# A change to a kernel

A Trainium2 kernel in Tile for eight cores. Each change is traced through the code before it is run; then its result is given, and at the end why.

## The inputs

From the reference program:

~~~python
kernel_name = 'mk_seq_postln_d1_jaxref_r4_2cc779'
~~~

The reference program's inputs, by name, type and shape, before any split over the cores:

~~~text
L0_attn_hidden_states: bfloat16 [4, 1024, 256]
L0_attn_in_proj_w: bfloat16 [1024, 256]
L0_attn_conv_w: bfloat16 [512, 1, 4]
L0_attn_conv_b: bfloat16 [512]
L0_attn_x_proj_w: bfloat16 [48, 512]
L0_attn_dt_proj_w: bfloat16 [512, 16]
L0_attn_dt_proj_b: bfloat16 [512]
L0_attn_A_log: bfloat16 [512, 16]
L0_attn_D: bfloat16 [512]
L0_attn_out_proj_w: bfloat16 [256, 512]
L0_ffn_w1: bfloat16 [256, 1024]
L0_ffn_b1: bfloat16 [1024]
L0_ffn_w2: bfloat16 [1024, 256]
L0_ffn_b2: bfloat16 [256]
~~~

## The kernel

This version passes the check below.

~~~python
import math
from contextlib import ExitStack
import concourse.bass as bass
from concourse import mybir
from concourse.libnrt import (
    PhysicalAddress,
    get_dma_mask_from_physical,
    logical_to_physical_core_id,
)
from concourse.kernels.custom_comms.operand import DstId, remote_transfer
F32 = mybir.dt.float32
BF16 = mybir.dt.bfloat16
F32R = mybir.dt.float32r
ACT = mybir.ActivationFunctionType
ALU = mybir.AluOpType
POOL = mybir.EngineType.Pool
CHUNKS = [(0, 512), (512, 256), (768, 256)]
FRONT = [(0, 512), (512, 512)]
P = 128
N = 16
EPS = 1e-5
def input_shard_spec():
    ax = ("core_a", "core_b")
    return {
        "L0_attn_hidden_states": (ax, None, None),
        "L0_attn_dt_proj_w": ("hbm", None),
        "L0_attn_dt_proj_b": ("hbm",),
        "L0_attn_A_log": ("hbm", None),
        "L0_attn_D": ("hbm",),
    }
def kernel(tc, ins, outs):
    nc = tc.nc
    out = outs[0]
    hs = ins["L0_attn_hidden_states"]
    w_in = ins["L0_attn_in_proj_w"]
    w_xp = ins["L0_attn_x_proj_w"]
    w_conv = ins["L0_attn_conv_w"]
    b_conv = ins["L0_attn_conv_b"]
    w_out = ins["L0_attn_out_proj_w"]
    with ExitStack() as st:
        cp = st.enter_context(tc.sbuf_pool(name="const", bufs=1))
        wk = st.enter_context(tc.sbuf_pool(name="work", bufs=2))
        dp = st.enter_context(tc.tile_pool(name="scratch", bufs=1, space=bass.MemoryType.DRAM))
        ps = st.enter_context(tc.psum_pool(name="ps", bufs=2))
        yr = [cp.tile([P, 2, 2, L // 2], BF16, name=f"yr{c}") for c, (_, L) in enumerate(CHUNKS)]
        fin = [dp.tile([8, P, L // 256, 256], BF16, name=f"fin{c}") for c, (_, L) in enumerate(CHUNKS)]
        st.enter_context(tc.manual_schedule())
        def rows(ap, start, n):
            return ap[bass.ds(start, n), :].rearrange("(t p) m -> p t m", p=P)
        hsn = cp.tile([P, 8, 256], BF16, name="hsn")
        wi = cp.tile([P, 6, 256], BF16, name="wi")
        cw = cp.tile([P, 4, 4], BF16, name="cw")
        cb = cp.tile([P, 4], BF16, name="cb")
        xp = cp.tile([48, 512], BF16, name="xp")
        dtw = cp.tile([P, 2, 16], BF16, name="dtw")
        dtb = cp.tile([P, 2], BF16, name="dtb")
        alog = cp.tile([P, 2, N], BF16, name="alog")
        dd = cp.tile([P, 2], BF16, name="dd")
        wo = cp.tile([P, 2, 512], BF16, name="wo")
        w1 = cp.tile([P, 2, 1024], BF16, name="w1")
        w2 = cp.tile([P, 8, 256], BF16, name="w2")
        b1 = cp.tile([P, 1024], BF16, name="b1")
        b2 = cp.tile([P, 256], BF16, name="b2")
        hres = [cp.tile([P, L // 256, 256], BF16, name=f"hres{c}") for c, (_, L) in enumerate(CHUNKS)]
        def load_hs(j0, nb):
            nc.sync.dma_start(
                out=hsn[:, j0 : j0 + nb, :],
                in_=hs[0, j0 * P : (j0 + nb) * P, :].rearrange("(j p) m -> p j m", p=P),
            )
        cwf = w_conv[:, :, :].rearrange("d o k -> d (o k)")
        cbf = b_conv[:].rearrange("(d o) -> d o", o=1)
        load_hs(0, 4)
        nc.scalar.dma_start(out=wi[:, 0:2, :], in_=rows(w_in, 0, 256))
        nc.sync.dma_start(out=wi[:, 2:4, :], in_=rows(w_in, 256, 256))
        nc.sync.dma_start(out=alog[:], in_=ins["L0_attn_A_log"][:, :].rearrange("(t p) n -> p t n", p=P))
        nc.scalar.dma_start(out=cw[:], in_=cwf.rearrange("(t p) k -> p t k", p=P))
        nc.sync.dma_start(out=xp[:], in_=w_xp[:, :])
        nc.scalar.dma_start(out=cb[:].unsqueeze(2), in_=cbf.rearrange("(t p) k -> p t k", p=P))
        nc.sync.dma_start(out=dtw[:], in_=ins["L0_attn_dt_proj_w"][:, :].rearrange("(t p) r -> p t r", p=P))
        nc.sync.dma_start(out=dtb[:].unsqueeze(2), in_=ins["L0_attn_dt_proj_b"][:].rearrange("(t p o) -> p t o", p=P, o=1))
        load_hs(4, 4)
        nc.sync.dma_start(out=dd[:].unsqueeze(2), in_=ins["L0_attn_D"][:].rearrange("(t p o) -> p t o", p=P, o=1))
        h_sp = nc.sync.partition_id() % 2
        nc.sync.dma_start(out=wi[:, 4:6, :], in_=rows(w_in, 512 + h_sp * 256, 256))
        def load_late():
            nc.sync.dma_start(out=wo[:], in_=w_out[:, :].rearrange("(t p) d -> p t d", p=P))
            for c, (t0, L) in enumerate(CHUNKS):
                nc.sync.dma_start(
                    out=hres[c][:],
                    in_=hs[0, bass.ds(t0 + h_sp * (L // 2), L // 2), :].rearrange("(p j) m -> p j m", p=P),
                )
            nc.sync.dma_start(out=w1[:], in_=ins["L0_ffn_w1"][:, :].rearrange("(t p) w -> p t w", p=P))
            nc.sync.dma_start(out=b1[0:1, :], in_=ins["L0_ffn_b1"][:].rearrange("(o w) -> o w", o=1))
            nc.sync.dma_start(out=w2[:], in_=ins["L0_ffn_w2"][:, :].rearrange("(t p) m -> p t m", p=P))
            nc.sync.dma_start(out=b2[0:1, :], in_=ins["L0_ffn_b2"][:].rearrange("(o w) -> o w", o=1))
        ident = cp.tile([P, P], BF16, name="ident")
        nc.gpsimd.memset(ident[:], 1.0)
        nc.gpsimd.affine_select(
            out=ident[:], in_=ident[:], compare_op=ALU.is_equal, fill=0.0, base=0, pattern=[[-1, P]], channel_multiplier=1
        )
        ones = cp.tile([P, P], BF16, name="ones")
        mhalf = cp.tile([P, 2], F32, name="mhalf")
        nc.gpsimd.memset(mhalf[:], -0.5)
        warm = cp.tile([1, 8], F32, name="warm")
        nc.gpsimd.memset(warm[:], 0.5)
        def table(func):
            w = wk.tile([1, 8], F32, name="warmo", bufs=1)
            nc.scalar.activation(out=w[:], in_=warm[:], func=func)
        def diag(out_ap, vec_ap, k):
            nc.gpsimd.affine_select(
                out=out_ap,
                in_=vec_ap.unsqueeze(2).to_broadcast([P, k, P]),
                compare_op=ALU.is_equal,
                fill=0.0,
                base=0,
                pattern=[[0, k], [-1, P]],
                channel_multiplier=1,
            )
        V, A, G = nc.vector, nc.scalar, nc.gpsimd
        NDA = 8
        da_buf = [cp.tile([P, 1024], F32, name=f"da{i}") for i in range(NDA)]
        for t in da_buf:
            nc.gpsimd.memset(t[:].rearrange("p (g l) -> p g l", l=256)[:, :, 0:1], 0.0)
        xs = cp.tile([P, 4, 1024 + 3], F32R, name="xs")
        nc.gpsimd.memset(xs[:, :, 0:3].bitcast(F32), 0.0)
        xpT = cp.tile([P, 4, 64], F32R, name="xpT")
        nc.gpsimd.memset(xpT[:, :, 16:32].bitcast(F32), 0.0)
        dcw = cp.tile([P, 16, P], F32R, name="dcw")
        diag(dcw[:, 4:8, :], cw[:, 1, :], 4)
        cwf32 = cp.tile([P, 4], F32, name="cwf32")
        nc.gpsimd.tensor_copy(out=cwf32[:], in_=cw[:, 0, :])
        cbf32 = cp.tile([P, 4], F32, name="cbf32")
        nc.gpsimd.tensor_copy(out=cbf32[:], in_=cb[:])
        diag(dcw[:, 8:16, :], cw[:, 2:4, :].rearrange("p t k -> p (t k)"), 8)
        aneg = cp.tile([P, 2, N], F32, name="aneg")
        dtb2 = cp.tile([P, 2], F32, name="dtb2")
        nc.gpsimd.tensor_scalar(out=dtb2[:], in0=dtb[:], scalar1=2.0, scalar2=None, op0=ALU.mult)
        dgd = cp.tile([P, 2, P], F32R, name="dgd")
        diag(dgd[:], dd[:], 2)
        diag(dcw[:, 0:4, :], cw[:, 0, :], 4)
        def mm_tile(shape, dt=F32):
            return ps.tile(shape, dt, name="mm", tag="mm", bufs=2)
        def big_tile(shape, dt=F32):
            return ps.tile(shape, dt, name="b", tag="b", bufs=2)
        def y_tile(d, shape, dt=F32):
            return ps.tile(shape, dt, name=f"y{d}", tag=f"y{d}", bufs=1)
        zero = cp.tile([P, P], BF16, name="zero")
        nc.vector.memset(zero[:], 0.0)
        nc.vector.memset(ones[:], 1.0)
        nc.vector.memset(b1[:], 0.0)
        nc.vector.memset(b2[:], 0.0)
        own_v = nc.vector.partition_id() % 2 * 2
        wsrc = zero[:, 0:P]
        wp = y_tile(0, [P, P])
        for _ in range(24):
            nc.tensor.matmul(wp[:], lhsT=wsrc, rhs=wsrc, start=True, stop=True)
        def fill(n, tile_fn):
            t = tile_fn([P, P])
            for _ in range(n):
                nc.tensor.matmul(t[:], lhsT=wsrc, rhs=wsrc, start=True, stop=True)
        def copy(eng, out, in_):
            if eng is nc.scalar:
                eng.copy(out=out, in_=in_)
            else:
                eng.tensor_copy(out=out, in_=in_)
        nc.scalar.activation(out=aneg[:], in_=alog[:], func=ACT.Exp)
        nc.gpsimd.tensor_scalar(out=aneg[:], in0=aneg[:], scalar1=-1.0, scalar2=None, op0=ALU.mult)
        hsT = cp.tile([P, 2, 1024], BF16, name="hsT")
        wiT = cp.tile([P, 2, 768], BF16, name="wiT")
        u = cp.tile([P, 4, 1024], F32R, name="u")
        sz = cp.tile([P, 2, 1024], BF16, name="sz")
        dtwT = cp.tile([16, 2, P], F32R, name="dtwT")
        delta = cp.tile([P, 2, 1024], F32, name="delta")
        duT = cp.tile([P, 8, 256], BF16, name="duT")
        bT = cp.tile([P, 8, N], BF16, name="bT")
        cdram = dp.tile([N, 1024], BF16, name="cdram")
        cbc = [cp.tile([P, N, L], BF16, name=f"cbc{L}") for L in (512, 256)]
        cbc.append(cbc[0][:].rearrange("p n (h l) -> p (n h) l", h=2)[:, 0:N, :])
        def t_hs(j0, nb, tile_fn, eng):
            if eng is not None:
                pts = [mm_tile([P, nb * P], BF16), big_tile([P, nb * P], BF16)]
                for m in range(2):
                    for j in range(nb):
                        nc.tensor.transpose(pts[m][:, j * P : (j + 1) * P], hsn[:, j0 + j, m * P : (m + 1) * P], ident[:])
                for m in range(2):
                    copy((A, V)[m], hsT[:, m, j0 * P : (j0 + nb) * P], pts[m][:])
                return
            pt = tile_fn([P, 2, nb * P], BF16)
            for m in range(2):
                for j in range(nb):
                    nc.tensor.transpose(pt[:, m, j * P : (j + 1) * P], hsn[:, j0 + j, m * P : (m + 1) * P], ident[:])
            return lambda e: copy(e, hsT[:, :, j0 * P : (j0 + nb) * P], pt[:])
        def t_wi(i0, eng):
            pt = mm_tile([P, 2, 256], BF16)
            for m in range(2):
                for i in range(2):
                    nc.tensor.transpose(pt[:, m, i * P : (i + 1) * P], wi[:, i0 + i, m * P : (m + 1) * P], ident[:])
            if eng is None:
                return lambda e: copy(e, wiT[:, :, i0 * P : (i0 + 2) * P], pt[:])
            copy(eng, wiT[:, :, i0 * P : (i0 + 2) * P], pt[:])
        def x_mm(pt, i, t0, L):
            for m in range(2):
                nc.tensor.matmul(pt, lhsT=wiT[:, m, i * P : (i + 1) * P], rhs=hsT[:, m, t0 : t0 + L], start=(m == 0), stop=(m == 1))
        def xpair(k, t0, L, eng):
            pt = mm_tile([P, 2, L])
            for i in range(2):
                for m in range(2):
                    nc.tensor.matmul(
                        pt[:, i, :], lhsT=wiT[:, m, (2 * k + i) * P : (2 * k + i + 1) * P], rhs=hsT[:, m, t0 : t0 + L],
                        start=(m == 0 and i == 0), stop=(m == 1), skip_group_check=True,
                    )
            copy(eng, xs[:, 2 * k : 2 * k + 2, 3 + t0 : 3 + t0 + L], pt[:])
        def zpair(t0, L):
            pt = mm_tile([P, 2, L])
            for i in range(2):
                for m in range(2):
                    nc.tensor.matmul(
                        pt[:, i, :], lhsT=wiT[:, m, (4 + i) * P : (5 + i) * P], rhs=hsT[:, m, t0 : t0 + L],
                        start=(m == 0 and i == 0), stop=(m == 1), skip_group_check=True,
                    )
            nc.scalar.activation(out=sz[:, :, t0 : t0 + L], in_=pt[:], func=ACT.Silu)
        pending = []
        def x_part(i, t0, L, tile_fn, eng, later=False):
            pt = tile_fn([P, L])
            x_mm(pt[:], i, t0, L)
            pending.append((eng, xs[:, i, 3 + t0 : 3 + t0 + L], pt))
            if not later:
                evac()
        def evac():
            eng, dst, pt = pending.pop(0)
            copy(eng, dst, pt[:])
        def conv_mm(pt, i, t0, L):
            for k in range(4):
                nc.tensor.matmul(pt, lhsT=dcw[:, i * 4 + k, :], rhs=xs[:, i, t0 + k : t0 + k + L], start=(k == 0), stop=(k == 3))
        def conv_act(pt, i, t0, L):
            nc.scalar.activation(out=u[:, i, t0 : t0 + L], in_=pt, func=ACT.Silu, bias=cbf32[:, i : i + 1], scale=1.0)
        def conv(i, t0, L, tile_fn=mm_tile):
            pt = tile_fn([P, L])
            conv_mm(pt[:], i, t0, L)
            conv_act(pt[:], i, t0, L)
        def conv_raw(i, t0, L):
            pt = mm_tile([P, L])
            conv_mm(pt[:], i, t0, L)
            nc.scalar.activation(out=u[:, i, t0 : t0 + L], in_=pt[:], func=ACT.Identity, bias=cbf32[:, i : i + 1])
        def silu_u(t0, L):
            nc.scalar.activation(out=u[:, :, t0 : t0 + L], in_=u[:, :, t0 : t0 + L].bitcast(F32), func=ACT.Silu)
        def z_raw(i, t0, L):
            pt = mm_tile([P, L])
            for m in range(2):
                nc.tensor.matmul(pt[:], lhsT=wiT[:, m, (4 + i) * P : (5 + i) * P], rhs=hsT[:, m, t0 : t0 + L], start=(m == 0), stop=(m == 1))
            nc.scalar.copy(out=sz[:, i, t0 : t0 + L], in_=pt[:])
        def silu_z(t0, L):
            nc.scalar.activation(out=sz[:, :, t0 : t0 + L], in_=sz[:, :, t0 : t0 + L], func=ACT.Silu)
        def z_part(i, t0, L):
            pt = mm_tile([P, L])
            for m in range(2):
                nc.tensor.matmul(pt[:], lhsT=wiT[:, m, (4 + i) * P : (5 + i) * P], rhs=hsT[:, m, t0 : t0 + L], start=(m == 0), stop=(m == 1))
            nc.scalar.activation(out=sz[:, i, t0 : t0 + L], in_=pt[:], func=ACT.Silu)
        xd_t = {}
        xdb_t = {}
        bt_p = {}
        dut_p = {}
        du_t = {}
        def xdbl(c, eng):
            t0, L = FRONT[c]
            pd = mm_tile([64, L])
            for k in range(4):
                nc.tensor.matmul(pd[:], lhsT=xpT[:, k, :], rhs=u[:, k, t0 : t0 + L], start=(k == 0), stop=(k == 3))
            xd = wk.tile([64, 512], BF16, name="xd", bufs=1)
            xdt = wk.tile([16, 512], F32R, name="xdt", bufs=1)
            copy(eng, xdt[:, 0:L], pd[0:16, :])
            xdb_t[c] = (pd, xd)
            xd_t[c] = xdt
        def xd_part(c, eng):
            t0, L = FRONT[c]
            pd, xd = xdb_t[c]
            copy(eng, xd[32:64, 0:L], pd[32:64, :])
            nc.sync.dma_start(out=cdram[:, t0 : t0 + L], in_=xd[48:64, 0:L])
            for k in range(3):
                if t0 <= CHUNKS[k][0] < t0 + L and k < 2:
                    load_cbc(k)
        def load_cbc(k):
            t0, L = CHUNKS[k]
            for q in range(4):
                nc.sync.dma_start(
                    out=cbc[k][:, q * 4 : (q + 1) * 4, :],
                    in_=cdram[q * 4 : (q + 1) * 4, t0 : t0 + L].partition_broadcast(P),
                )
        def bt_part(c, tile_fn=mm_tile):
            t0, L = FRONT[c]
            j0, nb = t0 // P, L // P
            pb = tile_fn([P, nb, N], BF16)
            for j in range(nb):
                nc.tensor.transpose(pb[:, j, :], xdb_t[c][1][32:48, j * P : (j + 1) * P], ident[32:48, 32:48])
            bt_p[c] = pb
        def bt_evac(c, eng):
            t0, L = FRONT[c]
            j0, nb = t0 // P, L // P
            copy(eng, bT[:, j0 : j0 + nb, :], bt_p[c][:])
        def dt_part(c, d):
            t0, L = FRONT[c]
            pv = mm_tile([P, L])
            nc.tensor.matmul(pv[:], lhsT=dtwT[:, d, :], rhs=xd_t[c][:, 0:L], start=True, stop=True)
            nc.scalar.activation(out=delta[:, d, t0 : t0 + L], in_=pv[:], func=ACT.Softplus, bias=dtb2[:, d : d + 1])
        def du_part(c, d):
            t0, L = FRONT[c]
            if d == 0:
                du_t[c] = wk.tile([P, 2, 512], BF16, name="du", bufs=1)
            nc.vector.tensor_tensor(
                out=du_t[c][:, d, 0:L], in0=delta[:, d, t0 : t0 + L], in1=u[:, bass.ds(own_v + d, 1), t0 : t0 + L].bitcast(F32).rearrange("p o l -> p (o l)"), op=ALU.mult
            )
        def dut_part(c, d):
            t0, L = FRONT[c]
            j0, nb = t0 // P, L // P
            pt = mm_tile([P, nb, P], BF16)
            for j in range(nb):
                nc.tensor.transpose(pt[:, j, :], du_t[c][:, d, j * P : (j + 1) * P], ident[:])
            dut_p[c, d] = pt
        def dut_evac(c, d, eng=V):
            t0, L = FRONT[c]
            j0, nb = t0 // P, L // P
            copy(eng, duT[:, j0 : j0 + nb, d * P : (d + 1) * P], dut_p[c, d][:])
        RING = 12
        ring = cp.tile([P, RING, 1024], BF16, name="ring")
        slots = []
        first = []
        for c, (_, L) in enumerate(CHUNKS):
            first.append(len(slots))
            for q in range(N * L // 1024):
                for d in range(2):
                    slots.append((c, q, d))
        NS = len(slots)
        da_t, db_t, b_t, pr_t, carry_t, a0_t, y_t = {}, {}, {}, {}, {}, {}, {}
        def EXP(s):
            if s >= NS:
                return
            c, q, d = slots[s]
            t0, L = CHUNKS[c]
            g = 1024 // L
            da = da_buf[s % NDA]
            da = da[:].rearrange("p (g l) -> p g l", l=L)
            da_t[s] = da
            for j in range(g):
                n = q * g + j
                nc.scalar.activation(out=da[:, j, 1:L], in_=delta[:, d, t0 + 1 : t0 + L], func=ACT.Exp, scale=aneg[:, d, n : n + 1])
        def DB(s):
            if s >= NS:
                return
            c, q, d = slots[s]
            if d:
                return
            t0, L = CHUNKS[c]
            j0, nb, g = t0 // P, L // P, 1024 // L
            db = wk.tile([P, g, nb, P], BF16, name="db", tag="db", bufs=3)
            nc.gpsimd.affine_select(
                out=db[:].rearrange("p g j t -> p (g j) t"),
                in_=bT[:, j0 : j0 + nb, q * g : (q + 1) * g].rearrange("p j g -> p g j").unsqueeze(3).to_broadcast([P, g, nb, P]),
                compare_op=ALU.is_equal, fill=0.0, base=0,
                pattern=[[0, g], [0, nb], [-1, P]], channel_multiplier=1,
            )
            db_t[c, q] = db
        def A0(c):
            t0, _ = CHUNKS[c]
            a0 = wk.tile([P, 2, N], F32, name="a0")
            carry_t[c] = wk.tile([P, 2, N], BF16, name="carry")
            a0_t[c] = a0
            for d in range(2):
                nc.scalar.activation(out=a0[:, d, :], in_=aneg[:, d, :], func=ACT.Exp, scale=delta[:, d, t0 : t0 + 1])
        def CARRY(c, k, eng=G):
            Lp = CHUNKS[c - 1][1]
            g = 1024 // Lp
            w = 8 // g
            r0 = (first[c - 1] + k * w) % RING
            last = ring[:, r0 : r0 + w, :].rearrange("p (q d) (j l) -> p d q j l", d=2, l=Lp)[:, :, :, :, Lp - 1]
            eng.tensor_tensor(
                out=carry_t[c][:, :, k * 4 : (k + 1) * 4].rearrange("p d (q j) -> p d q j", j=g),
                in0=a0_t[c][:, :, k * 4 : (k + 1) * 4].rearrange("p d (q j) -> p d q j", j=g),
                in1=last,
                op=ALU.mult,
            )
        def BMM(s):
            if s >= NS:
                return
            c, q, d = slots[s]
            t0, L = CHUNKS[c]
            j0, nb, g = t0 // P, L // P, 1024 // L
            b = big_tile([P, 1024])
            b_t[s] = b
            for j in range(g):
                for k in range(nb):
                    col = j * L + k * P
                    nc.tensor.matmul(
                        b[:, col : col + P], lhsT=duT[:, j0 + k, d * P : (d + 1) * P], rhs=db_t[c, q][:, j, k, :],
                        start=(col % 512 == 0), stop=(c == 0 and (col + P) % 512 == 0), skip_group_check=True,
                    )
            if c > 0:
                per = 512 // L
                bv = b[:].rearrange("p (j l) -> p j l", l=L)
                n0 = q * g
                for bk in range(2):
                    nc.tensor.matmul(
                        bv[:, bk * per : (bk + 1) * per, 0], lhsT=ident[:], rhs=carry_t[c][:, d, n0 + bk * per : n0 + (bk + 1) * per],
                        start=False, stop=True, skip_group_check=True,
                    )
        def hview(s):
            return ring[:, s % RING, :]
        def SCAN(s):
            da = da_t[s].rearrange("p g l -> p (g l)")
            parts = ((0, 512), (512, 1024)) if s == 0 else ((0, 1024),)
            for i, j in parts:
                nc.vector.tensor_tensor_scan(
                    out=hview(s)[:, i:j], data0=da[:, i:j], data1=b_t[s][:, i:j], initial=0.0, op0=ALU.mult, op1=ALU.add
                )
            if first[1] - NDA <= s < first[1]:
                nc.vector.memset(da_buf[s % NDA][:].rearrange("p (g l) -> p g l", l=512)[:, :, 256:257], 0.0)
        def CM(s, eng):
            c, q, d = slots[s]
            L = CHUNKS[c][1]
            g = 1024 // L
            pr = wk.tile([P, g, L], BF16, name="pr", tag="pr", bufs=3)
            pr_t[s] = pr
            eng.tensor_tensor(
                out=pr[:].rearrange("p g l -> p (g l)"), in0=hview(s), in1=cbc[c][:, q * g : (q + 1) * g, :].rearrange("p g l -> p (g l)"), op=ALU.mult
            )
        def YS(s):
            c, q, d = slots[s]
            t0, L = CHUNKS[c]
            g = 1024 // L
            joint = L == 256
            if q == 0 and (d == 0 or not joint):
                if joint:
                    y = y_tile(0 if c == 1 else 1, [P, 2, L])
                    y_t[c, 0], y_t[c, 1] = y[:, 0, :], y[:, 1, :]
                    y_t[c] = y
                else:
                    y_t[c, d] = y_tile(d, [P, L])[:]
            y = y_t[c, d]
            if "own" not in hold:
                hold["own"] = nc.tensor.partition_id() % 2 * 2
            own_t = hold["own"]
            if q == 0:
                nc.tensor.matmul(
                    y, lhsT=dgd[:, d, :], rhs=u[:, bass.ds(own_t + d, 1), t0 : t0 + L].rearrange("p o l -> p (o l)"), start=(d == 0 or not joint), stop=False, skip_group_check=True
                )
            for k in range(WARM.get(s, 0)):
                nc.tensor.matmul(y[:, 0:P], lhsT=wsrc, rhs=wsrc, start=False, stop=False, skip_group_check=True)
            for j in range(g):
                nc.tensor.matmul(
                    y, lhsT=ident[:], rhs=pr_t[s][:, j, :], start=False, stop=(q == N // g - 1 and j == g - 1), skip_group_check=True
                )
        hold = {}
        def t_hs_start():
            hold["hs"] = t_hs(4, 4, mm_tile, None)
        def t_wi_start():
            hold["wi"] = t_wi(4, None)
        L0 = CHUNKS[0][1]
        t_wi(0, V)
        t_hs(0, 4, mm_tile, V)
        t_wi(2, V)
        table(ACT.Silu)
        def b_tile(shape, dt=F32):
            return big_tile(shape, dt)
        def y0_tile(shape, dt=F32):
            return y_tile(0, shape, dt)
        def y1_tile(shape, dt=F32):
            return y_tile(1, shape, dt)
        wt = y0_tile([P, 448], BF16)
        xpp = wt[:, 0:192].rearrange("p (k c) -> p k c", k=4)
        dtp = wt[0:16, 192:448].rearrange("p (k c) -> p k c", k=2)
        for k in range(4):
            nc.tensor.transpose(xpp[:, k, :], xp[:, k * P : (k + 1) * P], ident[0:48, 0:48])
        for k in range(2):
            nc.tensor.transpose(dtp[:, k, :], dtw[:, k, :], ident[:])
        nc.vector.tensor_copy(out=xpT[:, :, 0:16], in_=xpp[:, :, 0:16])
        nc.vector.tensor_copy(out=xpT[:, :, 32:64], in_=xpp[:, :, 16:48])
        nc.vector.tensor_copy(out=dtwT[:], in_=dtp)
        x0 = mm_tile([P, L0])
        x_mm(x0[:], 0, 0, L0)
        x_part(1, 0, L0, b_tile, V)
        xc0 = delta[:, 0, 0:L0]
        nc.scalar.activation(out=xc0, in_=x0[:], func=ACT.Identity, scale=cwf32[:, 3:4], bias=cbf32[:, 0:1])
        x_part(2, 0, L0, y0_tile, A)
        x_part(3, 0, L0, y1_tile, A)
        for k in (2, 1, 0):
            o = 3 - k
            nc.vector.scalar_tensor_tensor(
                out=xc0[:, o:], in0=x0[:, 0 : L0 - o], scalar=cwf32[:, k : k + 1], in1=xc0[:, o:], op0=ALU.mult, op1=ALU.add
            )
        nc.vector.tensor_copy(out=xs[:, 0, L0 : L0 + 3], in_=x0[:, L0 - 3 : L0])
        conv(1, 0, L0, b_tile)
        nc.scalar.activation(out=u[:, 0, 0:L0], in_=xc0, func=ACT.Silu)
        conv(2, 0, L0, b_tile)
        conv(3, 0, L0, y0_tile)
        table(ACT.Softplus)
        xdbl(0, V)
        xd_part(0, V)
        fill(9, y0_tile)
        dt_part(0, 0)
        dt_part(0, 1)
        table(ACT.Exp)
        bt_part(0, y1_tile)
        fill(20, y0_tile)
        bt_evac(0, V)
        DB(0)
        DB(2)
        du_part(0, 0)
        dut_part(0, 0)
        dut_evac(0, 0)
        EXP(0)
        BMM(0)
        du_part(0, 1)
        dut_part(0, 1)
        dut_evac(0, 1, A)
        t_hs_start()
        BMM(1)
        fill(8, y0_tile)
        EXP(1)
        EXP(2)
        woT = cp.tile([P, 4, 256], BF16, name="woT")
        def t_wo(k):
            pt = mm_tile([P, 2, 256], BF16)
            for kk in range(2):
                for m in range(2):
                    kt = k * 2 + kk
                    nc.tensor.transpose(pt[:, kk, m * P : (m + 1) * P], wo[:, m, kt * P : (kt + 1) * P], ident[:])
            nc.scalar.copy(out=woT[:, 2 * k : 2 * k + 2, :], in_=pt[:])
        eps_t = cp.tile([P, 1], F32, name="eps_t")
        nc.gpsimd.memset(eps_t[:], EPS)
        def ln_stats(src, key, fast):
            J = src.shape[1]
            stats = wk.tile([P, 2, 6], F32, name="stats")
            mv = wk.tile([P, 2, 2], F32, name="mv", bufs=4)
            rstd = wk.tile([P, 2], F32, name="rstd", bufs=4)
            for j in range(J):
                nc.vector.bn_stats(out=stats[:, j, :], in_=src[:, j, :])
            for j in range(J):
                nc.vector.bn_aggr(out=mv[:, j, :], in_=stats[:, j, :])
            if fast:
                nc.scalar.activation(out=rstd[:, 0:J], in_=mv[:, 0:J, 1], func=ACT.Sqrt, bias=eps_t[:])
                nc.vector.reciprocal(out=rstd[:, 0:J], in_=rstd[:, 0:J])
            else:
                nc.vector.tensor_scalar(out=rstd[:, 0:J], in0=mv[:, 0:J, 1], scalar1=EPS, scalar2=None, op0=ALU.add)
                nc.gpsimd.tensor_tensor(out=rstd[:, 0:J], in0=rstd[:, 0:J], in1=mhalf[:, 0:J], op=ALU.pow)
            ln_t[key] = (src, rstd, mv)
        def ln_apply(key, dst, fast):
            src, rstd, mv = ln_t[key]
            J = src.shape[1]
            if fast:
                for j in range(J):
                    nc.vector.tensor_scalar(
                        out=dst[:, j, :], in0=src[:, j, :], scalar1=mv[:, j, 0:1], scalar2=rstd[:, j : j + 1], op0=ALU.subtract, op1=ALU.mult
                    )
                return
            nb = wk.tile([P, 2], F32, name="nb", bufs=4)
            nc.vector.scalar_tensor_tensor(out=nb[:, 0:J], in0=mv[:, 0:J, 0], scalar=-1.0, in1=rstd[:, 0:J], op0=ALU.mult, op1=ALU.mult)
            for j in range(J):
                nc.scalar.activation(out=dst[:, j, :], in_=src[:, j, :], func=ACT.Identity, scale=rstd[:, j : j + 1], bias=nb[:, j : j + 1])
        ln_t = {}
        cc = st.enter_context(
            tc.collective(replica_groups=[list(range(8))], shared_outs=[t[:] for t in yr] + [t[:] for t in fin], sems=2 * len(CHUNKS))
        )
        def arms(engines=(POOL,)):
            for arm in tc.SwitchCoreId(engines, n=512):
                base = arm.logical - arm.logical % 8
                yield arm, arm.logical % 8, lambda r: logical_to_physical_core_id(base + r, arm.node_id_4, trn_type="TRN2")
        def pick(mask, n):
            es = [e for e in range(16) if mask >> e & 1]
            return es[:n]
        yg_t, fo_t, x1_t, x1T_t, hT_t, po_t = {}, {}, {}, {}, {}, {}
        def YG(c):
            t0, L = CHUNKS[c]
            H = L // 2
            yg = wk.tile([P, 2, 2, H], BF16, name="yg", tag=f"yg{c}", bufs=1)
            yg_t[c] = yg
            if c in y_t:
                nc.vector.tensor_tensor(
                    out=yg[:].rearrange("p s d l -> p d s l"), in0=y_t[c][:].rearrange("p d (s l) -> p d s l", s=2),
                    in1=sz[:, :, t0 : t0 + L].rearrange("p d (s l) -> p d s l", s=2), op=ALU.mult,
                )
        def YGD(c, d):
            t0, L = CHUNKS[c]
            nc.vector.tensor_tensor(
                out=yg_t[c][:, :, d, :], in0=y_t[c, d].rearrange("p (s l) -> p s l", s=2),
                in1=sz[:, d, t0 : t0 + L].rearrange("p (s l) -> p s l", s=2), op=ALU.mult,
            )
        def SEND(c):
            for arm, r, phys in arms():
                me = arm.pa.phys
                tr = []
                taken = 0
                for s in range(2):
                    dst = phys((r & ~1) + s)
                    es = pick(get_dma_mask_from_physical(me, dst) & ~taken, 8)
                    mask = sum(1 << e for e in es)
                    taken |= mask
                    pa = PhysicalAddress.from_phys(dst)
                    tr.append(
                        remote_transfer(
                            dst_ids=[DstId(rid=pa.rid, pnc=pa.pnc)], dma_engine_mask=mask, remote_sem=cc.sems[c].sem,
                            src=yg_t[c][:, s, :, :], dst=yr[c][:, r & 1, :, :],
                        )
                    )
                cc.remote_dma_fused(tr)
            cc.wait_inc(cc.sems[c], 16, acquire=[yr[c][:]])
        def NT(c):
            return CHUNKS[c][1] // 256
        def T1(c, tile_fn=mm_tile):
            nt = NT(c)
            fo_t[c] = wk.tile([P, nt, 256], BF16, name="fo", tag=f"fo{c}", bufs=1)
            po = tile_fn([P, nt, 256])
            for j in range(nt):
                nc.tensor.matmul(po[:, j, :], lhsT=ident[:], rhs=hres[c][:, j, :], start=(j == 0), stop=False, skip_group_check=True)
                for k in range(4):
                    lhs = yr[c][:, k // 2, k % 2, :].rearrange("p (t j) -> p j t", j=nt)[:, j, :]
                    nc.tensor.matmul(
                        po[:, j, :], lhsT=lhs, rhs=woT[:, k, :], start=False, stop=(k == 3 and j == nt - 1), skip_group_check=True
                    )
            po_t[c, 0] = po
        def ST(c, k, fast=False):
            ln_stats(po_t[c, k][:], (c, k), fast)
        def AP1(c, fast=False):
            x1 = wk.tile([P, 2, 256], BF16, name="x1")
            x1_t[c] = x1
            ln_apply((c, 0), x1[:], fast)
        def T2(c, tile_fn=mm_tile):
            nt = NT(c)
            pt = tile_fn([P, nt, 2, P], BF16)
            for j in range(nt):
                for m in range(2):
                    nc.tensor.transpose(pt[:, j, m, :], x1_t[c][:, j, m * P : (m + 1) * P], ident[:])
            x1T = wk.tile([P, 2, 2, P], BF16, name="x1T", bufs=1)
            x1T_t[c] = x1T
            nc.scalar.copy(out=x1T[:, 0:nt], in_=pt[:])
        def AP2(c, fast=False):
            ln_apply((c, 1), fo_t[c][:], fast)
        ph_t = {}
        def T3b(c, j, q, tile_fn=mm_tile):
            ph = tile_fn([P, 4, P])
            ph_t[c, j, q] = ph
            for w in range(4):
                wt = q * 4 + w
                nc.tensor.matmul(
                    ph[:, w, :], lhsT=b1[:, wt * P : (wt + 1) * P], rhs=ones[:], start=(w == 0), stop=False, skip_group_check=True
                )
        def T3m(c, j, q, eng):
            if q == 0:
                hT_t[c, j] = wk.tile([P, 8, P], BF16, name="hT")
            hT = hT_t[c, j]
            ph = ph_t[c, j, q]
            for w in range(4):
                wt = q * 4 + w
                for m in range(2):
                    nc.tensor.matmul(
                        ph[:, w, :], lhsT=w1[:, m, wt * P : (wt + 1) * P], rhs=x1T_t[c][:, j, m, :],
                        start=False, stop=(w == 3 and m == 1), skip_group_check=True,
                    )
            if eng is nc.scalar:
                nc.scalar.activation(out=hT[:, 4 * q : 4 * q + 4, :], in_=ph[:], func=ACT.Relu)
            else:
                nc.vector.tensor_scalar(out=hT[:, 4 * q : 4 * q + 4, :], in0=ph[:], scalar1=0.0, scalar2=None, op0=ALU.max)
        def T3(c, j, q, eng):
            T3b(c, j, q)
            T3m(c, j, q, eng)
        def T4(c, j, tile_fn=mm_tile):
            if j == 0:
                po_t[c, 1] = tile_fn([P, NT(c), 256])
            pf = po_t[c, 1][:, j, :]
            last = NT(c) - 1
            nc.tensor.matmul(pf, lhsT=ones[:], rhs=b2[:], start=(j == 0), stop=False, skip_group_check=True)
            nc.tensor.matmul(pf, lhsT=ident[:], rhs=x1_t[c][:, j, :], start=False, stop=False, skip_group_check=True)
            for w in range(8):
                nc.tensor.matmul(pf, lhsT=hT_t[c, j][:, w, :], rhs=w2[:, w, :], start=False, stop=(w == 7 and j == last), skip_group_check=True)
        def T5(c):
            t0, L = CHUNKS[c]
            H = L // 2
            fo = fo_t[c]
            fs = cc.sems[len(CHUNKS) + c]
            for arm, r, phys in arms((POOL, mybir.EngineType.SP)):
                me = arm.pa.phys
                es = pick(get_dma_mask_from_physical(me, phys(0)), 8)
                pa = PhysicalAddress.from_phys(phys(0))
                cc.remote_dma_fused(
                    [
                        remote_transfer(
                            dst_ids=[DstId(rid=pa.rid, pnc=pa.pnc)], dma_engine_mask=sum(1 << e for e in es),
                            remote_sem=fs.sem, src=fo[:].rearrange("p j m -> p (j m)"), dst=fin[c][r, :, :, :].rearrange("p j m -> p (j m)"),
                        )
                    ]
                )
                if r == 0:
                    cc.wait_inc(fs, 64, acquire=[fin[c][:]])
                    nc.sync.dma_start(
                        out=out[:, t0 : t0 + L, :].rearrange("b (x t) m -> b x (t m)", x=16),
                        in_=fin[c][:].rearrange("(b h) p j m -> b (h p j m)", h=2).rearrange("b (x f) -> b x f", x=16),
                    )
        f1, f2 = first[1], first[2]
        F1 = FRONT[1]
        DVE_CM = {4, 9, 14, 19, 24, 29, 31}
        WARM = {s: 7 for s in range(NS)}
        for s in range(10):
            WARM[s] = 0
        for s in range(24, 29):
            WARM[s] = 2
        pre = {
            13: [lambda: CARRY(1, 1)],
            15: [lambda: CARRY(1, 2)],
            17: [lambda: CARRY(1, 3)],
            19: [lambda: CARRY(2, 0)],
            21: [lambda: CARRY(2, 1)],
            23: [lambda: CARRY(2, 2)],
            26: [lambda: CARRY(2, 3)],
        }
        post = {
            0: [lambda: hold["hs"](V), lambda: EXP(3)],
            1: [lambda: x_part(0, *F1, mm_tile, A), lambda: x_part(1, *F1, mm_tile, A), lambda: EXP(4), load_late],
            2: [lambda: x_part(2, *F1, mm_tile, A), lambda: x_part(3, *F1, mm_tile, A), lambda: EXP(5), lambda: EXP(6)],
            3: [t_wi_start, lambda: EXP(7), lambda: conv_raw(0, *F1)],
            4: [lambda: hold["wi"](V), lambda: EXP(8), lambda: conv_raw(1, *F1)],
            5: [lambda: EXP(9), lambda: conv_raw(2, *F1)],
            6: [lambda: EXP(10), lambda: conv_raw(3, *F1)],
            7: [lambda: EXP(11), lambda: table(ACT.Silu), lambda: z_part(0, *FRONT[0]), lambda: silu_u(*F1), lambda: z_part(1, *FRONT[0])],
            8: [lambda: xdbl(1, A), lambda: xd_part(1, A), lambda: z_part(0, *F1)],
            9: [lambda: z_part(1, *F1), lambda: table(ACT.Softplus), lambda: bt_part(1), lambda: bt_evac(1, A), lambda: dt_part(1, 0), lambda: dt_part(1, 1)],
            10: [lambda: A0(1), lambda: EXP(12), lambda: EXP(13)],
            11: [lambda: CARRY(1, 0, V), lambda: A0(2), lambda: du_part(1, 0), lambda: EXP(14)],
            12: [lambda: dut_part(1, 0), lambda: du_part(1, 1), lambda: EXP(15), lambda: EXP(16)],
            13: [lambda: dut_evac(1, 0), lambda: dut_part(1, 1), lambda: EXP(17), lambda: EXP(18), lambda: t_wo(0)],
            14: [lambda: dut_evac(1, 1), lambda: t_wo(1), lambda: EXP(19)],
            17: [lambda: YG(0), lambda: YGD(0, 0), lambda: load_cbc(2)],
            18: [lambda: YGD(0, 1), lambda: SEND(0)],
            19: [lambda: T1(0)],
            20: [lambda: ST(0, 0)],
            21: [lambda: AP1(0)],
            22: [lambda: T2(0)],
            23: [lambda: T3(0, 0, 0, A)],
            24: [lambda: T3(0, 0, 1, A)],
            25: [lambda: T3(0, 1, 0, A)],
            26: [lambda: T3(0, 1, 1, A), lambda: YG(1), lambda: SEND(1)],
            27: [lambda: T4(0, 0, y0_tile), lambda: T1(1)],
            28: [lambda: T4(0, 1), lambda: ST(1, 0), lambda: table(ACT.Sqrt)],
            29: [lambda: AP1(1), lambda: ST(0, 1)],
            30: [lambda: T2(1), lambda: T3(1, 0, 0, A), lambda: AP2(0), lambda: T5(0)],
            31: [lambda: YS(NS - 2), lambda: T3(1, 0, 1, A), lambda: T4(1, 0, y0_tile)],
        }
        for s in range(NS):
            for fn in pre.get(s, ()):
                fn()
            DB(s + 4)
            if s:
                BMM(s + 1)
            SCAN(s)
            if s - 1 in DVE_CM:
                CM(s - 1, V)
            if s not in DVE_CM:
                CM(s, G)
            if s >= 15:
                EXP(s + 5)
            if s == NS - 1:
                YS(s - 2)
            for fn in post.get(s, ()):
                fn()
            if 2 <= s < NS - 1:
                YS(s - 2)
        CM(NS - 1, V)
        YS(NS - 1)
        YG(2)
        SEND(2)
        ST(1, 1, True)
        AP2(1, True)
        fill(16, b_tile)
        T1(2)
        T3b(2, 0, 0)
        T3b(2, 0, 1, b_tile)
        ST(2, 0, True)
        AP1(2, True)
        T5(1)
        T2(2, b_tile)
        T3m(2, 0, 0, A)
        T3m(2, 0, 1, V)
        T4(2, 0)
        ST(2, 1, True)
        AP2(2, True)
        T5(2)
~~~

## The check

Each version is built for the chip and then run in the instruction-level simulator with its race detector on. The run must end, and the outputs must be finite and agree with the reference within bounds. A version can fail by a data race, a semaphore race, a deadlock, NaN or inf, wrong values, a read of memory that it has not written, or a refusal by the build. The simulator fills memory that was never written with NaN and refuses most reads of bytes that still belong to an earlier tile. Tile gives a tile its slot at its first write; tiles of one tag take their slots in the order in which the code first writes them, while other ready work may be reordered; a deadlock over slots is found when the kernel is built. The race detector takes semaphore waits and drains, with what follows from them, as order. Queue order serves between TensorE's matmuls and transposes, except in the row-tile case below; on another engine it does not order a compute instruction's write after an earlier compute instruction's read, whatever the distance. It also counts as data races, when nothing orders them, two engines on one PSUM bank and 32-partition quadrant, reads included; two matmuls from different row tiles of one tiling mode into one bank and quadrant; and two Pool instructions in which different Q7 cores both read or both write the same 16 partitions, the cores being counted from each operand's start partition. A wait on an engine's compute instruction covers its earlier compute instructions. Most reads of SBUF or PSUM bytes last written under another tensor's name are refused, padding included.

## Change 1, to the kernel above

~~~diff
--- before.py
+++ after.py
@@ -695,9 +695,9 @@
                     )
         f1, f2 = first[1], first[2]
         F1 = FRONT[1]
-        DVE_CM = {4, 9, 14, 19, 24, 29, 31}
+        DVE_CM = {4, 11, 14, 19, 24, 29, 31}
         WARM = {s: 7 for s in range(NS)}
-        for s in range(10):
+        for s in range(8):
             WARM[s] = 0
         for s in range(24, 29):
             WARM[s] = 2
@@ -712,20 +712,22 @@
         }
         post = {
             0: [lambda: hold["hs"](V), lambda: EXP(3)],
-            1: [lambda: x_part(0, *F1, mm_tile, A), lambda: x_part(1, *F1, mm_tile, A), lambda: EXP(4), load_late],
-            2: [lambda: x_part(2, *F1, mm_tile, A), lambda: x_part(3, *F1, mm_tile, A), lambda: EXP(5), lambda: EXP(6)],
+            1: [lambda: x_part(0, *F1, mm_tile, A), lambda: x_part(1, *F1, mm_tile, V), lambda: EXP(4), load_late],
+            2: [lambda: x_part(2, *F1, mm_tile, A), lambda: x_part(3, *F1, mm_tile, V), lambda: EXP(5), lambda: EXP(6)],
             3: [t_wi_start, lambda: EXP(7), lambda: conv_raw(0, *F1)],
             4: [lambda: hold["wi"](V), lambda: EXP(8), lambda: conv_raw(1, *F1)],
             5: [lambda: EXP(9), lambda: conv_raw(2, *F1)],
             6: [lambda: EXP(10), lambda: conv_raw(3, *F1)],
-            7: [lambda: EXP(11), lambda: table(ACT.Silu), lambda: z_part(0, *FRONT[0]), lambda: silu_u(*F1), lambda: z_part(1, *FRONT[0])],
-            8: [lambda: xdbl(1, A), lambda: xd_part(1, A), lambda: z_part(0, *F1)],
-            9: [lambda: z_part(1, *F1), lambda: table(ACT.Softplus), lambda: bt_part(1), lambda: bt_evac(1, A), lambda: dt_part(1, 0), lambda: dt_part(1, 1)],
-            10: [lambda: A0(1), lambda: EXP(12), lambda: EXP(13)],
-            11: [lambda: CARRY(1, 0, V), lambda: A0(2), lambda: du_part(1, 0), lambda: EXP(14)],
+            7: [lambda: EXP(11), lambda: table(ACT.Silu), lambda: z_part(0, *FRONT[0]), lambda: z_part(1, *FRONT[0])],
+            8: [lambda: z_part(0, *F1), lambda: silu_u(*F1), lambda: z_part(1, *F1), lambda: table(ACT.Softplus)],
+            9: [lambda: xdbl(1, A)],
+            10: [lambda: xd_part(1, V), lambda: dt_part(1, 0), lambda: dt_part(1, 1), lambda: bt_part(1), lambda: A0(1), lambda: EXP(12)],
+            11: [lambda: bt_evac(1, V), lambda: CARRY(1, 0, V), lambda: EXP(13), lambda: A0(2), lambda: du_part(1, 0), lambda: EXP(14)],
             12: [lambda: dut_part(1, 0), lambda: du_part(1, 1), lambda: EXP(15), lambda: EXP(16)],
-            13: [lambda: dut_evac(1, 0), lambda: dut_part(1, 1), lambda: EXP(17), lambda: EXP(18), lambda: t_wo(0)],
-            14: [lambda: dut_evac(1, 1), lambda: t_wo(1), lambda: EXP(19)],
+            13: [lambda: dut_evac(1, 0), lambda: dut_part(1, 1), lambda: EXP(17), lambda: EXP(18)],
+            14: [lambda: dut_evac(1, 1), lambda: EXP(19)],
+            15: [lambda: t_wo(0)],
+            16: [lambda: t_wo(1)],
             17: [lambda: YG(0), lambda: YGD(0, 0), lambda: load_cbc(2)],
             18: [lambda: YGD(0, 1), lambda: SEND(0)],
             19: [lambda: T1(0)],
@@ -749,7 +751,9 @@
             if s:
                 BMM(s + 1)
             SCAN(s)
-            if s - 1 in DVE_CM:
+            if s == 11:
+                CM(11, V)
+            elif s - 1 in DVE_CM and s != 12:
                 CM(s - 1, V)
             if s not in DVE_CM:
                 CM(s, G)
~~~

### Trace

1. The diff, hunk by hunk.
- `DVE_CM` has 11 in place of 9. It picks the engine that writes `pr` (tag `pr`, 3 slots).
- `range(8)`: `WARM[8]` and `WARM[9]` become 7, adding zero matmuls into y0 and y1.
- `post[1]`, `post[2]`: the copies of `x_part(1)` and `x_part(3)` go from A to V (PSUM mm to `xs`).
- `post[7]` to `post[11]`: z_part, `silu_u`, `xdbl`, `xd_part`, `dt_part`, `bt_part`, `bt_evac`, `A0(1)`, EXP(12) and EXP(13) are reordered. `xd_part` and `bt_evac` go to V. Touched, among others: tag mm (2 slots), `xd`, `xdt`, `cdram`, `cbc[1]`, `delta`, `bT`, `a0`.
- `post[13]` to `post[16]`: `t_wo` moves to 15 and 16.
- Loop: `CM(11, V)` is issued at s=11, and s=12 is skipped.

2. Slot counts: chunk 0 has 16*512/1024 = 8 q times 2 d = 16 slots; chunks 1 and 2 have 8 each. So `first` = [0, 16, 24] and NS = 32.

3. Is every CM issued exactly once? At s=4 nothing goes to G, and s=5 issues CM(4, V). At s=9, 9 is no longer in the set, so `CM(s, G)` runs; at s=10, `s - 1` = 9 is not in the set, so there is no repeat. At s=11 the new branch issues CM(11, V) and G skips it; at s=12 `s != 12` suppresses the repeat and CM(12, G) runs. s=15 gives CM(14, V). CM(31) stands after the loop. Each is issued once.

4. Does CM(11, V) read a written ring slot? `SCAN(s)` precedes it in the same iteration and writes ring slot 11. It is V after V; the Trainium skill says the drain does not protect a same-engine read after write, but both accesses name the `ring` tile, and Tile generates the semaphore. `cbc[0][:, 10:12, :]` was loaded by `xd_part(0, V)`. Closed.

5. `pr` slots: CM(11) is the twelfth first write, so it takes the slot of pr(8), read by YS(8) at the end of s=10. PE reaches YS(8) after that iteration's dt and bt matmuls. Could these wait on a V instruction behind CM(11)? They need `xdt` (A, s=9), `xd` (V, s=10), the release of pd (A and V, s=10 at the latest) and the release of dt0 (softplus on A). All V parts precede CM(11), and `bt_evac` comes after it but frees only the bt slot. No cycle. CM(9, G) needs YS(6), issued at s=8. Closed.

6. mm slots in PE order from s=7: z0, z1, z0', z1', pd, dt0, dt1, bt, dut0, dut1, wo0, wo1, then T1(0). Each needs the release of the one two before.
- pd needs z0' and dt0 needs z1': both Silu on A at s=8.
- dt1 needs pd: `copy(eng, xd[32:64, 0:L], pd[32:64, :])` on V at s=10. V has only SCAN(10) ahead, whose BMM(10) was issued at s=9.
- bt needs dt0 and dut0 needs dt1: softplus at s=10.
- dut1 (s=13) needs bt: V at s=11.
- wo0 (s=15) needs dut0, evacuated at s=13; wo1 (s=16) needs dut1, evacuated at s=14.
- T1(0) at s=19 needs wo0, copied by A at s=15.
Every release precedes its demand. No deadlock.

7. Bank conflict between row tiles? `dt_part` has K=16 at partitions 0:16, and `bt_part` transposes `xdb_t[c][1][32:48, ...]`, K=16 at row 32: different row tiles, plausibly one tiling mode. bt takes the slot of dt0, so the same bank. PE queue order would not serve here. But the slot is released only after the softplus reading dt0, and that activation waits for the dt0 matmul; the bt transpose waits on A. The chain orders them. dt1, the immediate neighbour, is in the other mm bank.

8. pd read by A (0:16) and V (32:64): different 32-partition quadrants, which the Trainium skill's PSUM page says may be accessed together. Both are reads. Start partition 32 on V matches `xd_part(0, V)` in form and lies on a quadrant boundary.

9. The x_part copies on V: `xs[:, 1, 515:1027]` and `xs[:, 3, 515:1027]`. V may read PSUM and write SBUF; F32R output through `tensor_copy` is an ordinary cast or copy. conv_raw(1) at s=4 and conv_raw(3) at s=6 read columns 512 to 1026; 512:515 come from the front chunk. The mm slots: x3 needs x1's release on V after SCAN(1); wi needs x2 (A); conv_raw(0) needs x3 on V after SCAN(2). SCAN(2) needs BMM(2), issued at s=1. No cycle.

10. Is `u` raw when read? conv_raw(0..3) end at s=6; `silu_u(*F1)` at s=8 precedes `xdbl(1, A)` at s=9 and du_part at s=11. YS at q == 0 of chunk 0 reads columns 0:512 only. The two F1 z_parts read `wiT[:, :, 512:768]`, evacuated at s=4. Closed.

11. Is `delta` or `a0` read too early? dt_part(1, 0) and dt_part(1, 1) stand before `A0(1)` in `post[10]`. A0(1) makes `carry_t[1]` before `CARRY(1, 0, V)` at s=11. That reads ring slots 0 to 3; SCAN(12), which overwrites slot 0, comes at s=12. A0(2) at s=11 follows the softplus that wrote column 768. CARRY(1, 1) is in `pre[13]`. Closed.

12. `bT` blocks 4 to 7: `bt_evac(1, V)` at s=11; the first reader is DB(16) at s=12, since DB(15) returns on d=1. duT d=0 is evacuated at s=13, before BMM(16) at s=15; d=1 at s=14, before BMM(17) at s=16. Fits.

13. EXP order: 11 at s=7, 12 at 10, 13 and 14 at 11, 15 and 16 at 12, 17 and 18 at 13, 19 at 14, 20 at 15. None is lost. EXP(12) reuses da_buf[4], read by SCAN(4); EXP(13) at s=11 precedes SCAN(13). EXP(17) uses da_buf[1], whose column 256 was cleared after SCAN(9).

14. `cdram`: xd_part(1) writes columns 512:1024, then `load_cbc(1)`; k=2 fails `k < 2`. cbc[1] is first read by CM(16). xd has one slot: its chunk 0 readers, bt_part(0) and the DMA, are long issued. Closed.

15. WARM: YS(8) and YS(9) add `wsrc` times `wsrc`, which is zero, with `start=False` into y0 and y1, opened at YS(0) and YS(1). Finite zeros, no bits cleared. woT is complete at s=16, before T1(0) at s=19.

16. Weighing: no fault was found. The riskiest new access is bt_part's row-32 transpose in the bank just used by dt_part's row-0 matmul; the two-slot mm rule with the softplus read closes it. The next is CM(11, V) waiting on YS(8), closed by the V parts that PE needs before YS(8), which precede CM(11). The forecast is a pass.

Verdict before the run: it passes the check (chance of passing: 89 in 100).

### Result

The version passed the check.

## Why change 1 passed

A near version read memory that it had not written, or went out of bounds:

~~~text
concourse.bass_interp.WorkerFailure: Worker process crashed during simulation: 1 (exit code 1), 2 (exit code 1), 3 (exit code 1), 4 (exit code 1), 5 (exit code 1), 6 (exit code 1), 7 (exit code 1), 8 (exit code 1)
Worker 1 raised RuntimeError: Attempt to read data for sbuf tensor bT_226 (id: 54) accessed memory that's uninitialized
(The other workers' errors are in this exception's `raised`, and on stderr.)
~~~

From that version to this one (the hunks that bear on the fault; 3 others are left out):

~~~diff
--- before.py
+++ after.py
@@ -721,8 +721,8 @@
             7: [lambda: EXP(11), lambda: table(ACT.Silu), lambda: z_part(0, *FRONT[0]), lambda: z_part(1, *FRONT[0])],
             8: [lambda: z_part(0, *F1), lambda: silu_u(*F1), lambda: z_part(1, *F1), lambda: table(ACT.Softplus)],
-            9: [lambda: xdbl(1, A), lambda: xd_part(1, A)],
-            10: [lambda: dt_part(1, 0), lambda: dt_part(1, 1), lambda: A0(1), lambda: EXP(12)],
-            11: [lambda: bt_part(1), lambda: CARRY(1, 0, V), lambda: EXP(13), lambda: A0(2), lambda: du_part(1, 0), lambda: EXP(14)],
-            12: [lambda: bt_evac(1, V), lambda: dut_part(1, 0), lambda: du_part(1, 1), lambda: EXP(15), lambda: EXP(16)],
+            9: [lambda: xdbl(1, A)],
+            10: [lambda: xd_part(1, V), lambda: dt_part(1, 0), lambda: dt_part(1, 1), lambda: bt_part(1), lambda: A0(1), lambda: EXP(12)],
+            11: [lambda: bt_evac(1, V), lambda: CARRY(1, 0, V), lambda: EXP(13), lambda: A0(2), lambda: du_part(1, 0), lambda: EXP(14)],
+            12: [lambda: dut_part(1, 0), lambda: du_part(1, 1), lambda: EXP(15), lambda: EXP(16)],
             13: [lambda: dut_evac(1, 0), lambda: dut_part(1, 1), lambda: EXP(17), lambda: EXP(18)],
             14: [lambda: dut_evac(1, 1), lambda: EXP(19)],
~~~

The place where this could most easily have broken is `bT` for the second front half. `DB(16)` is the first reader of blocks 4 to 7 (`j0, nb = t0 // P, L // P` gives 4 and 2 for chunk 1, so it reads blocks 4 and 5). It is issued by `DB(s + 4)` at the top of s=12, before `post[12]` runs.

The passing version writes those blocks with `bt_evac(1, V)` at the head of `post[11]`, one iteration earlier. `bt_part(1)` stands in `post[10]`, after `xd_part(1, V)` has filled `xd`. Tile then sees a write followed by a read and orders V before Pool.

The near version has `bt_part(1)` in `post[11]` and `bt_evac(1, V)` in `post[12]`. There `DB(16)` precedes the write in program order, so nothing makes it wait, and `bT` blocks 4 and 5 have never been written. The message names `bT_226` as uninitialized, which fits; the instruction is not named, but `DB` is the only printed reader of `bT`.

The other moved work also keeps its order: `xdbl`, `dt_part` and `A0(1)` precede `EXP(12)` to `EXP(16)`, `CARRY(1, 0, V)` and the first `DB` and `BMM` of chunk 1.

On a chip. No chip run of this version is shown, and a pass in the simulator leaves that open.

The trace in hindsight. Step 12 decided it: it places `bt_evac(1, V)` at s=11 and the first reader `DB(16)` at s=12, the exact pair the near version inverts. Step 16 ranks the row-tile bank reuse and CM(11, V) as riskiest instead and does not mention `bT`.

Step 5's claim "CM(9, G) needs YS(6), issued at s=8" holds: CM(9) is the tenth first write over three slots, so it takes the slot of pr(6), and YS(6) is issued at s=8. 

Step 7 left "plausibly one tiling mode" as a guess, closed by the softplus read; the pass agrees with that closure in the simulator only.

To carry over. When an evacuation is moved between `post` entries of a software-pipelined loop, find its first reader including prefetches such as `DB(s + 4)` at the top of the iteration, and check that the write is issued before that reader: for a reader at the top of the iteration, in an earlier one.
